# A change to a kernel

A Trainium2 kernel in Tile. Each change is traced through the code before it is run; then its result is given, and at the end why.

## The inputs

The reference program's inputs, by name, type and shape:

~~~text
x: float32 [16, 192, 32, 32]
L0_conv_ln_w: float32 [192]
L0_conv_ln_b: float32 [192]
L0_conv_w_up: float32 [192, 768]
L0_conv_b_up: float32 [768]
L0_conv_conv_k: float32 [384, 4]
L0_conv_conv_b: float32 [384]
L0_conv_w_q: float32 [384, 384]
L0_conv_w_k: float32 [384, 384]
L0_conv_w_i: float32 [1152, 12]
L0_conv_b_i: float32 [12]
L0_conv_w_f: float32 [1152, 12]
L0_conv_b_f: float32 [12]
L0_conv_skip: float32 [384]
L0_conv_mh_w: float32 [384]
L0_conv_mh_b: float32 [384]
L0_conv_w_down: float32 [384, 192]
L0_conv_b_down: float32 [192]
L0_conv_w_lin: float32 [192, 192]
L0_conv_b_lin: float32 [192]
L0_conv_conv2_w: float32 [192, 192, 3, 3]
L0_conv_conv2_b: float32 [192]
L0_conv_bn_g: float32 [192]
L0_conv_bn_b: float32 [192]
L1_conv_norm_w: float32 [192]
L1_conv_norm_b: float32 [192]
L1_conv_skip_scale: float32 [1]
L1_conv_in_proj_w: float32 [768, 192]
L1_conv_conv_w: float32 [384, 4]
L1_conv_conv_b: float32 [384]
L1_conv_x_proj_w: float32 [44, 384]
L1_conv_dt_proj_w: float32 [384, 12]
L1_conv_dt_proj_b: float32 [384]
L1_conv_A_log: float32 [384, 16]
L1_conv_D: float32 [384]
L1_conv_out_proj_w: float32 [192, 384]
L1_conv_proj_w: float32 [192, 192]
L1_conv_proj_b: float32 [192]
L2_conv_w: float32 [192, 1, 3, 3]
L2_conv_b: float32 [192]
L2_conv_gamma: float32 [192]
L2_conv_beta: float32 [192]
L3_conv_W_in: float32 [192, 768]
L3_conv_b_in: float32 [768]
L3_conv_conv_w: float32 [384, 1, 4, 4]
L3_conv_conv_b: float32 [384]
L3_conv_x_proj_w: float32 [4, 44, 384]
L3_conv_dt_proj_w: float32 [4, 384, 12]
L3_conv_dt_proj_b: float32 [4, 384]
L3_conv_A_log: float32 [4, 384, 16]
L3_conv_Ds: float32 [4, 384]
L3_conv_ln_g: float32 [384]
L3_conv_ln_b: float32 [384]
L3_conv_W_out: float32 [384, 192]
L3_conv_b_out: float32 [192]
L3_conv_dw_w: float32 [192, 1, 3, 3]
L3_conv_dw_b: float32 [192]
L3_conv_bn_g: float32 [192]
L3_conv_bn_b: float32 [192]
L3_conv_bn_mean: float32 [192]
L3_conv_bn_var: float32 [192]
L3_conv_pw_w: float32 [192, 192]
L3_conv_pw_b: float32 [192]
L3_conv_r_w: float32 [2, 192]
L3_conv_r_b: float32 [2]
~~~

## The kernel

This version passes the check below. Parts that the changes do not touch are left out, as marked.

~~~python
import math
import numpy as np
import concourse.bacc as bacc
import concourse.bass as bass
import concourse.tile as tile
from concourse import mybir
from concourse.bass_utils import run_bass_kernel_spmd
F32 = mybir.dt.float32
AF = mybir.ActivationFunctionType
ALU = mybir.AluOpType
AX = mybir.AxisListType
PSUM = bass.MemoryType.PSUM
DRAM = bass.MemoryType.DRAM
ADD, SUB, MUL, MAX, MIN, POW = ALU.add, ALU.subtract, ALU.mult, ALU.max, ALU.min, ALU.pow
C = 192
HP = 96
DI = 384
S = 1024
W = 32
NH, DH = 12, 32
NS, RK = 16, 12
XD = RK + 2 * NS
U = 512
NCH = U // 128
EPS = 1e-5
LNEXP = "natural_log_exp_and_others"
class Pack:
    def __init__(self, parts):
        self.parts, self.cols, self.at = parts, [], {}
    def add(self, name, a):
        a = np.asarray(a, np.float32)
        self.at[name] = (sum(c.shape[1] for c in self.cols), a.shape[1])
        self.cols.append(a)
    def vec(self, name, v):
        v = np.asarray(v, np.float32)
        v = v.reshape(v.shape[0], -1)
        n = v.shape[0] // self.parts
        v = v.reshape(n, self.parts, -1).transpose(1, 0, 2).reshape(self.parts, -1)
        self.add(name, v)
    def array(self):
        return np.ascontiguousarray(np.concatenate(self.cols, axis=1))
# ... lines 42 to 72 left out
def taps(w):
    c, n, m = w.shape
    return np.asarray(w, np.float32).reshape(c // 32, 32, n, m).transpose(1, 3, 0, 2).reshape(32 * m, -1)
# ... lines 76 to 103 left out
    def in96(w):
        return w.reshape(2, HP, -1).transpose(1, 0, 2)
    def in128(w):
        return w.reshape(w.shape[0] // 128, 128, -1).transpose(1, 0, 2)
    def dt_rows(w, b):
        o = np.zeros((64, DI), np.float32)
        o[:RK], o[XD] = w.T, b
        return o
    def pair(f, *v):
        rows = [np.concatenate([f(*(x[k] for x in v)), f(*(x[k + 2] for x in v))]) for k in range(2)]
        return np.stack(rows, 1)[: 64 + XD + 1]
    def x_rows(w):
        return np.concatenate([w, np.zeros((64 - XD, DI), np.float32)])
# ... lines 117 to 150 left out
def halves(n=S, step=512):
    return [slice(i, i + step) for i in range(0, n, step)]
def lag(n):
    for _ in range(n):
        yield
def finish(steps):
    for _ in steps:
        pass
class Side:
    def __init__(self):
        self.tasks, self.counts = [], {}
    def add(self, kind, steps, start, end):
        self.tasks.append([kind, steps, start, end, 0])
# ... lines 164 to 178 left out
    def close(self):
        self.tick(float("inf"))
class Chunk:
    def __init__(self, unit, c, g):
        self.unit, self.c, self.g = unit, c, g
        self.tok = slice(c * 128, c * 128 + 128)
class Unit:
    def __init__(self, b, half, colmajor, rev, carry_in, carry_out):
        self.b, self.half, self.colmajor, self.rev = b, half, colmajor, rev
        self.carry_in, self.carry_out = carry_in, carry_out
        self.c, self.ready = {}, False
class Program:
    def __init__(self, tc, ins, out, at):
        self.tc, self.nc, self.ins, self.out = tc, tc.nc, ins, out
        self.at96, self.at128, self.atc, self.atc0 = at
        self.nb = ins["x"].shape[0]
    def v96(self, name, i=0, n=1):
        o = self.at96[name][0]
        return self.p96[:, o + i : o + i + n]
    def v128(self, name, i=0, n=1):
        o = self.at128[name][0]
        return self.p128[:, o + i : o + i + n]
    def k(self, name, parts=128):
        o, n = self.atc[name]
        return self.const[:parts, o : o + n]
    def k0(self, name, parts=128):
        o, n = self.atc0[name]
        return self.const0[:parts, o : o + n]
    def load(self, pool, name, shape):
        t = pool.tile(shape, F32, name=name)
        src = self.ins[name]
        if len(shape) > 3:
            src = src.rearrange("p a (b c) -> p a b c", b=shape[2])
        self.nc.sync.dma_start(t, src)
        return t
    def pow_mhalf(self, v):
        p, n = v.shape
        self.nc.gpsimd.tensor_tensor(v, v, self.k("mhalf", p)[:, :n], POW)
    def run(self):
        tc, nc = self.tc, self.nc
        with tc.tile_pool(name="const", bufs=1) as cp, tc.tile_pool(name="scratch", bufs=1, space=DRAM) as dp:
            self.p96 = self.load(cp, "p96", list(self.ins["p96"].shape))
            self.p128 = self.load(cp, "p128", list(self.ins["p128"].shape))
            self.const = self.load(cp, "const", list(self.ins["const"].shape))
            self.y0 = dp.tile([self.nb, HP, 2, S], F32, name="y0")
            self.x2 = dp.tile([self.nb, HP, 2, S], F32, name="x2")
            self.y2 = dp.tile([self.nb, HP, 2, S], F32, name="y2")
            self.x3 = dp.tile([self.nb, HP, 2, S], F32, name="x3d")
            self.x1 = dp.tile([self.nb, HP, 2, S], F32, name="x1d")
            self.xf1 = dp.tile([self.nb, HP, 2, S], F32, name="xf1d")
            self.sz3 = dp.tile([2, 2, 128, 3, 512], F32, name="sz3")
            self.bn0 = cp.tile([HP, 2, 2], F32, name="bn0")
            self.bn2 = cp.tile([HP, 2, 2], F32, name="bn2")
# ... lines 232 to 234 left out
    def batch_norm(self, pool, g, b, into):
        nc = self.nc
        for m in range(2):
            mv = pool.tile([HP, 2], F32, name="bnmv")
            nc.vector.bn_aggr(mv, self.stats[:, m].rearrange("p a b -> p (a b)"))
            r = pool.tile([HP, 1], F32, name="bnr")
            nc.vector.tensor_scalar(r, mv[:, 1:2], EPS, None, ADD)
            self.pow_mhalf(r)
            nc.vector.tensor_tensor(into[:, m, 0:1], r, self.v96(g, m), MUL)
            t = pool.tile([HP, 1], F32, name="bnt")
            nc.vector.tensor_tensor(t, mv[:, 0:1], into[:, m, 0:1], MUL)
            nc.vector.tensor_tensor(into[:, m, 1:2], self.v96(b, m), t, SUB)
    def group_norm(self, pool, psum, x):
        nc = self.nc
        st = pool.tile([HP, 2, 2, 6], F32, name="gnst")
        mv = pool.tile([HP, 2, 2], F32, name="gnmv")
# ... lines 251 to 254 left out
        ps = psum.tile([128, 512], F32, name="mm")
        nc.tensor.matmul(ps[:HP, :2], self.k("group", HP), mv[:, :, 0], start=True, stop=True)
        mean = pool.tile([HP, 2], F32, name="gnmean")
        nc.vector.tensor_copy(mean, ps[:HP, :2])
        d = pool.tile([HP, 2], F32, name="gnd")
        nc.vector.tensor_tensor(d, mv[:, :, 0], mean, SUB)
        q = pool.tile([HP, 2], F32, name="gnq")
        nc.vector.tensor_tensor(q, d, d, MUL)
        nc.vector.tensor_tensor(q, q, mv[:, :, 1], ADD)
        ps = psum.tile([128, 512], F32, name="mm")
        nc.tensor.matmul(ps[:HP, :2], self.k("group", HP), q, start=True, stop=True)
        r = pool.tile([HP, 2], F32, name="gnr")
        nc.vector.tensor_scalar(r, ps[:HP, :2], EPS, None, ADD)
        self.pow_mhalf(r)
        return mean, r, d
    def layer_norm(self, pool, psum, xs, outs, ones, p, n):
        nc = self.nc
        mean = psum.tile([128, 512], F32, name="mm")
# ... lines 273 to 276 left out
        var = psum.tile([128, 512], F32, name="mm")
        for i, o in enumerate(outs):
            sq = pool.tile([128, 512], F32, name="lnsq", bufs=1)
            nc.scalar.activation(sq[:p, :n], o, AF.Square)
            nc.tensor.matmul(var[:p, :n], ones, sq[:p, :n], start=i == 0, stop=i == len(xs) - 1)
        r = pool.tile([128, 512], F32, name="lnr", bufs=1)
# ... lines 283 to 286 left out
    def bank(self, psum, name="mm"):
        return psum.tile([128, 512], F32, name=name, bufs=1)
    def group_norm_slices(self, pool, psum, x):
        nc = self.nc
        st = pool.tile([HP, 2, 2, 6], F32, name="gnst")
        mv = pool.tile([HP, 2, 2], F32, name="gnmv")
        for m in range(2):
            for i, h in enumerate(halves()):
                nc.vector.bn_stats(st[:, m, i], x[:, m, h])
            yield
        for m in range(2):
            nc.vector.bn_aggr(mv[:, m], st[:, m].rearrange("p a b -> p (a b)"))
        yield from lag(2)
        ps = self.bank(psum)
        nc.tensor.matmul(ps[:HP, :2], self.k("group", HP), mv[:, :, 0], start=True, stop=True)
        yield
        mean = pool.tile([HP, 2], F32, name="gnmean")
        nc.vector.tensor_copy(mean, ps[:HP, :2])
        d = pool.tile([HP, 2], F32, name="gnd")
        nc.vector.tensor_tensor(d, mv[:, :, 0], mean, SUB)
        q = pool.tile([HP, 2], F32, name="gnq")
        nc.vector.tensor_tensor(q, d, d, MUL)
        nc.vector.tensor_tensor(q, q, mv[:, :, 1], ADD)
        yield from lag(2)
        ps = self.bank(psum)
        nc.tensor.matmul(ps[:HP, :2], self.k("group", HP), q, start=True, stop=True)
        yield
        r = pool.tile([HP, 2], F32, name="gnr")
        nc.vector.tensor_scalar(r, ps[:HP, :2], EPS, None, ADD)
        self.pow_mhalf(r)
        yield from lag(2)
        return mean, r, d
    def layer_norm_slices(self, pool, psum, xs, outs, ones, p, n):
# ... lines 320 to 328 left out
        for i, o in enumerate(outs):
            sq = pool.tile([128, 512], F32, name="lnsq", bufs=1)
# ... lines 331 to 334 left out
        r = pool.tile([128, 512], F32, name="lnr", bufs=1)
# ... lines 336 to 341 left out
    def layer0(self):
        tc = self.tc
        with (
            tc.tile_pool(name="w0", bufs=1) as wp,
            tc.tile_pool(name="s0", bufs=2) as sp,
            tc.tile_pool(name="b0", bufs=2) as bp,
            tc.tile_pool(name="d0", bufs=3, space=DRAM) as dp,
            tc.tile_pool(name="ps0", bufs=2, space=PSUM) as psum,
        ):
            self.layer0_weights(wp, bp, psum)
            self.stats = wp.tile([HP, 2, 2 * self.nb, 6], F32, name="stats")
# ... lines 353 to 373 left out
    def layer0_weights(self, wp, bp, psum):
        nc = self.nc
        self.const0 = self.load(wp, "const0", list(self.ins["const0"].shape))
        self.w_up = self.load(wp, "w0_up", [HP, 2, 2 * DI])
        self.w_q = self.load(wp, "w0_q", [128, 3, DI])
# ... lines 379 to 383 left out
        self.b_up = wp.tile([128, 6], F32, name="b_up")
        ps = psum.tile([128, 512], F32, name="mm")
# ... lines 386 to 394 left out
        self.w_g = wp.tile([128, 3, 44], F32, name="w_g")
        qt = bp.tile([128, 3, U], F32, name="q")[:, :, :DI]
        kt = bp.tile([128, 3, U], F32, name="k")[:, :, :DI]
        nc.sync.dma_start(qt, self.ins["w0_qt"])
        nc.sync.dma_start(kt, self.ins["w0_kt"])
        for c in range(3):
            ps = psum.tile([128, 512], F32, name="mm")
# ... lines 402 to 409 left out
        for i in range(2):
            v1 = wp.tile([128, NH, DH + 1], F32, name=f"v1{i}")
            nc.vector.memset(v1, 1.0)
            yp = wp.tile([HP, 2, W + 2, W + 2], F32, name=f"ypad{i}")
# ... lines 414 to 416 left out
    def layer0_conv2(self, b, part, bp, psum):
# ... lines 418 to 420 left out
        ps = psum.tile([128, 512], F32, name="conv", bufs=1)
# ... lines 422 to 430 left out
        y = bp.tile([HP, 512], F32, name="y", bufs=1)
# ... lines 432 to 434 left out
    def layer0_front(self, i, sp, bp, dp, psum):
# ... lines 436 to 439 left out
        if first:
            x = self.image[b] = bp.tile([HP, 2, S], F32, name="x", bufs=1)
# ... lines 442 to 449 left out
        xn = bp.tile([HP, 2, U], F32, name="xn", bufs=1)
# ... lines 451 to 455 left out
        xin = bp.tile([128, 3, U + 3], F32, name="xin")
# ... lines 457 to 460 left out
        xact = bp.tile([128, 3, U], F32, name="xact")
        sz = bp.tile([128, 3, U], F32, name="sz")
        for t in range(6):
            ps = psum.tile([128, 512], F32, name="mm")
# ... lines 465 to 480 left out
        xl = bp.tile([HP, 2, U], F32, name="xl")
        for m in range(2):
            ps = psum.tile([128, 512], F32, name="mm")
# ... lines 484 to 496 left out
        for w, name, scale in ((self.w_q, "q", 1.0), (self.w_k, "k", DH**-0.5)):
            o = unit[name] = bp.tile([128, 3, U], F32, name=name)
            for t in range(3):
                ps = psum.tile([128, 512], F32, name="mm")
# ... lines 501 to 521 left out
    def layer0_gates(self, unit, carry, sp, dp, psum):
        nc = self.nc
        ps = psum.tile([128, 512], F32, name="mm")
# ... lines 525 to 529 left out
        u = sp.tile([NH, U], F32, name="ug", bufs=1)
        nc.vector.tensor_scalar(u, ps[:NH], self.v128("0gates", 0)[:NH], None, ADD)
        f = sp.tile([NH, U], F32, name="fg", bufs=1)
        nc.vector.tensor_copy(f, ps[32:44])
        bf = self.v128("0gates", 1)[:NH]
        a = sp.tile([NH, U], F32, name="ag", bufs=1)
# ... lines 536 to 541 left out
        m = sp.tile([NH, U + 1], F32, name="mg", bufs=1)
# ... lines 543 to 547 left out
        unit["m"] = sp.tile([NH, 1], F32, name="mend")
        nc.vector.tensor_copy(unit["m"], m[:, U : U + 1])
        s = sp.tile([NH, U], F32, name="sg", bufs=1)
        nc.vector.tensor_tensor_scan(s, self.k0("reset", NH), f, 0.0, MUL, ADD)
        nc.vector.tensor_tensor(u, u, s, SUB)
        a = sp.tile([NH, U], F32, name="ag", bufs=1)
        nc.vector.tensor_tensor(a, s, m[:, 1:], SUB)
        unit["u"] = u
        unit["row"] = dp.tile([NH, U], F32, name="row")
        nc.sync.dma_start(unit["row"], a)
        yield
        w = unit["w"] = sp.tile([NH, NCH, 128], F32, name="wg", bufs=1)
# ... lines 560 to 565 left out
    def layer0_decays(self, unit, sp, psum):
        nc = self.nc
        ps = psum.tile([128, 512], F32, name="mm")
# ... lines 569 to 579 left out
        uw = unit["uw"] = sp.tile([128, NCH, 2, NH], F32, name="uw")
        nc.vector.tensor_copy(uw, ps[:, :n].rearrange("p (c j h) -> p c j h", c=NCH, j=2))
        dec = unit["dec"] = sp.tile([128, 3, NCH], F32, name="dec")
        nc.vector.tensor_copy(dec, ps[:, n : n + 3 * NCH].rearrange("p (g c) -> p g c", g=3))
    def layer0_weigh(self, k, bp):
        nc = self.nc
        e = k.e = bp.tile([128, NH, 128], F32, name="e")
        nc.sync.dma_start(e, k.unit["row"][:, k.tok].partition_broadcast(128))
        nc.gpsimd.tensor_tensor(e, e, self.k0("mask")[:, None, :].to_broadcast([128, NH, 128]), ADD)
        nc.gpsimd.tensor_tensor(e, e, k.unit["uw"][:, k.c, 0][:, :, None].to_broadcast([128, NH, 128]), ADD)
        nc.scalar.activation(e, e, AF.Exp)
    def layer0_scores(self, k, bp, psum):
        nc = self.nc
        q, k_, xin = k.unit["q"], k.unit["k"], k.unit["xin"]
        k.s = [psum.tile([128, 3, 128], F32, name="s", bufs=4) for _ in range(4)]
# ... lines 595 to 599 left out
        k.kt = bp.tile([128, DI], F32, name="kt")
        ps = psum.tile([128, 512], F32, name="mm")
# ... lines 602 to 605 left out
        ps = psum.tile([128, 512], F32, name="mm")
# ... lines 607 to 612 left out
    def layer0_step(self, g, n, chunks, sp, bp, psum):
        nc = self.nc
        k, new = chunks.get(g), None
        last = chunks.pop(g - 2, None)
# ... lines 617 to 619 left out
        if k:
            ev = k.e.rearrange("p (i j) t -> p j i t", j=4)
            p = []
            for j in range(4):
                p.append(bp.tile([128, 3, 128], F32, name="p", bufs=3))
                nc.vector.tensor_tensor(p[j], k.s[j], ev[:, j], MUL)
            vr = bp.tile([128, NH, DH + 1], F32, name="vr", bufs=1)
# ... lines 627 to 635 left out
            if g % (S // 128):
                it = psum.tile([128, 512], F32, name="mm")
# ... lines 638 to 642 left out
                h = bp.tile([128, NH, DH + 1], F32, name="h")
# ... lines 644 to 647 left out
            num = psum.tile([128, NH, DH + 1], F32, name="num", bufs=1)
# ... lines 649 to 651 left out
            if it is None:
                h = bp.tile([128, NH, DH + 1], F32, name="h")
# ... lines 654 to 667 left out
    def layer0_state(self, k, vr, last, bp, psum):
        nc = self.nc
        ps = psum.tile([128, 512], F32, name="mm")
# ... lines 671 to 675 left out
        new = k.state = bp.tile([128, 3, 132], F32, name="state")
# ... lines 677 to 680 left out
        if last is not None:
            for i in range(3):
                nc.vector.scalar_tensor_tensor(
                    new[:, i], last.state[:, i], k.unit["dec"][:, i, k.c : k.c + 1], new[:, i], MUL, ADD
                )
    def layer0_norm(self, k, h, sp, bp):
        nc = self.nc
        x = h[:, :, :DH]
        mean = sp.tile([128, NH], F32, name="mhm")
        nc.vector.tensor_reduce(mean, x, AX.X, ADD)
        nc.vector.tensor_scalar(mean, mean, 1.0 / DH, None, MUL)
        hs = k.hs = bp.tile([128, NH, DH], F32, name="hs")
        nc.gpsimd.tensor_tensor(hs, x, mean[:, :, None].to_broadcast([128, NH, DH]), SUB)
        sq = bp.tile([128, NH, DH], F32, name="sq", bufs=1)
        nc.scalar.activation(sq, hs, AF.Square)
        d = sp.tile([128, NH], F32, name="den")
        nc.vector.tensor_tensor(d, h[:, :, DH], h[:, :, DH], MUL)
        nc.vector.tensor_scalar(d, d, 1.0, EPS, MAX, MUL)
        var = sp.tile([128, NH], F32, name="mhv")
# ... lines 700 to 704 left out
    def layer0_output(self, k, bp, psum):
        nc = self.nc
        if k.c == 0:
            k.unit["ht"] = bp.tile([128, 3, U], F32, name="ht", bufs=1)
        ht = k.unit["ht"][:, :, k.tok]
        ps = psum.tile([128, 512], F32, name="mm")
# ... lines 711 to 718 left out
    def layer0_down(self, unit, psum):
# ... lines 720 to 723 left out
        for m in range(2):
            ps = psum.tile([128, 512], F32, name="mm")
# ... lines 726 to 734 left out
    def scan_rows(self, seen, w_x, n, bp, dp, psum):
# ... lines 736 to 742 left out
        dbl = bp.tile([m, 512], F32, name="dbl", bufs=n)
        nc.scalar.activation(dbl, ps[:m], AF.Identity, bias=self.k("ones_row", m))
        row = dp.tile([n, NS, 512], F32, name="row", bufs=5)
# ... lines 746 to 752 left out
        bt = bp.tile([128, 4, n, NS], F32, name="bt", bufs=4)
# ... lines 754 to 758 left out
    def scan_prep(self, u, rows, q, xc, xt, new, w_dt, bp, psum):
# ... lines 760 to 764 left out
        u.dt = bp.tile([128, 3, 512], F32, name="dt")
        for t in range(3):
            ps = self.bank(psum, "mp")
            nc.tensor.matmul(ps, w_dt[:, t * 128 : (t + 1) * 128], dbl, start=True, stop=True)
            yield from lag(2)
            e = bp.tile([128, 512], F32, name="lnsq", bufs=1)
# ... lines 771 to 775 left out
        u.ut = bp.tile([128, 4, DI], F32, name="ut")
        flat, xflat = u.ut.rearrange("p c d -> p (c d)"), xt.rearrange("p c d -> p (c d)")
        blocks = [divmod(i, 3) for i in range(12)]
        if new:
# ... lines 780 to 788 left out
        for j in range(3):
# ... lines 790 to 795 left out
            yield
        u.ready = True
    def scan_run(self, units, side, bp, psum):
        nc = self.nc
        ident = self.k("ident")
        steps = [(u, n) for u in units for n in range(NS)]
        xbt, xb, da, h = {}, {}, {}, {}
        last = []
        def in_order(ins):
            if last:
                self.tc.add_manual_dep(
                    ins.ins, last.pop(), mybir.DependencyInfo(mybir.DependencyClass.NoSync, mybir.DependencyReason.DATA)
                )
            last.append(ins.ins.name)
        def times_b(i):
            if i >= len(steps):
                return
            u, n = steps[i]
            assert u.ready
            t = xbt[i] = bp.tile([128, 4, DI], F32, name="xbt")
            for c in range(4):
                b = u.bt[:, c, n : n + 1]
                if c == 3 and n % 2:
                    nc.gpsimd.tensor_scalar(t[:, c], u.ut[:, c], b, None, MUL)
                else:
                    nc.scalar.activation(t[:, c], u.ut[:, c], AF.Copy, scale=b)
            c_n = u.c[n] = bp.tile([128, 512], F32, name="cb", bufs=4)
            nc.sync.dma_start(c_n, u.row[n : n + 1, :].partition_broadcast(128))
        def decay(i, t):
            if i >= len(steps):
                return
            u, n = steps[i]
            da[i, t] = bp.tile([128, 512], F32, name="da", bufs=5)
            nc.scalar.activation(da[i, t], u.dt[:, t], AF.Exp, scale=u.neg_a(t, n))
        def turn(i, t):
            if i >= len(steps):
                return
            xb[i, t] = psum.tile([128, 512], F32, name="xb", bufs=3)
            for c in range(4):
                in_order(nc.tensor.transpose(
                    xb[i, t][:, c * 128 : (c + 1) * 128], xbt[i][:, c, t * 128 : (t + 1) * 128], ident
                ))
        def scan(i, t):
            u, n = steps[i]
            first = u.carry_in is None
            if t == 0:
                h[i] = bp.tile([128, 3, 512], F32, name="h", bufs=4)
            hv, dv, xv = h[i][:, t], da.pop((i, t)), xb.pop((i, t))
            if u.rev:
                hv, dv, xv = hv[:, ::-1], dv[:, ::-1], xv[:, ::-1]
            nc.vector.tensor_tensor_scan(hv, dv, xv, 0.0 if first else u.carry_in[:, n, t : t + 1], MUL, ADD)
        def times_c(i):
            u, n = steps[i]
            if u.carry_out is not None:
                end = 0 if u.rev else 511
                nc.gpsimd.tensor_copy(u.carry_out[:, n], h[i][:, :, end])
            nc.gpsimd.tensor_tensor(h[i], h[i], u.c.pop(n)[:, None, :].to_broadcast([128, 3, 512]), MUL)
        def total(i, part):
            if i < 0:
                return
            u, n = steps[i]
            if n == 0 and part == 0:
                u.y = psum.tile([128, 12, 128], F32, name="y", bufs=1)
            for j in range(4 * part, 4 * part + 4):
                c, t = divmod(j, 3)
                in_order(nc.tensor.matmul(
                    u.y[:, j], h[i][:, t, c * 128 : (c + 1) * 128], ident, is_transpose=True,
                    start=n == 0 and j % 4 == 0, stop=n == NS - 1, skip_group_check=True,
                ))
            if part == 2:
                h.pop(i)
                if n == NS - 1:
                    u.finish(u.y.rearrange("p a b -> p (a b)"))
# ... lines 869 to 889 left out
    def add_sum(self, t, y):
        for h in halves(4 * DI):
            self.nc.vector.tensor_tensor(t[:, h], t[:, h], y[:, h], ADD)
    def skip(self, d, x, into):
        self.nc.gpsimd.tensor_tensor(into, x, d[:, None, :].to_broadcast([128, 4, DI]), MUL)
        yield
    def untranspose(self, y, t, ps):
        for c in range(4):
            self.nc.tensor.transpose(
                ps[:, c * 128 : (c + 1) * 128], y[:, c, t * 128 : (t + 1) * 128], self.k("ident")
            )
    def layer12(self):
        tc = self.tc
        with (
            tc.tile_pool(name="w1", bufs=1) as wp,
            tc.tile_pool(name="s1", bufs=2) as sp,
            tc.tile_pool(name="b1", bufs=2) as bp,
            tc.tile_pool(name="d1", bufs=3, space=DRAM) as dp,
            tc.tile_pool(name="ps1", bufs=2, space=PSUM) as psum,
        ):
            self.layer1_weights(wp, dp, psum)
            self.rep = 18 * (W + 2), 8
            self.stats = wp.tile([HP, 2, 2 * self.nb, 6], F32, name="stats")
            self.image = {b: {} for b in range(self.nb)}
            side, units = Side(), []
            w_x = [self.w_x[:, t] for t in range(3)]
            def prep(u):
                u.xt = bp.tile([128, 4, DI], F32, name="xtok", bufs=1)
                xc = self.image[u.b]["xc"]
                rows = yield from self.scan_rows(xc[:, :, 512 * u.half : 512 * u.half + 512], w_x, 1, bp, dp, psum)
                yield from self.scan_prep(u, rows, 0, xc, u.xt, True, self.w_dt, bp, psum)
            def skip(u):
                u.sum = bp.tile([128, 4, DI], F32, name="ysum", bufs=1)
                yield from self.skip(self.d, u.xt, u.sum)
            carry = [wp.tile([128, NS, 3], F32, name=f"carry{i}") for i in range(2)]
            for b in range(self.nb):
                for half in range(2):
                    c = carry[b % 2]
                    u = Unit(b, half, False, False, c if half else None, None if half else c)
                    u.neg_a = lambda t, n: self.neg_a[:, t * NS + n : t * NS + n + 1]
                    u.finish = lambda y, u=u: self.add_sum(u.sum.rearrange("p c d -> p (c d)"), y)
                    units.append(u)
            for b in range(self.nb):
                at = 2 * NS * b
                if b:
                    side.add("gate", self.layer1_gated(units[2 * b - 1], psum), at + 2, at + 3.6)
                    side.add("out", self.layer1_out(b - 1, bp, psum), at + 3.6, at + 6)
                side.add("skip", skip(units[2 * b]), at + 3.8, at + 4)
                side.add("prep", prep(units[2 * b + 1]), at + 4, at + 14)
                side.add("silu", self.layer1_gate(b, bp, psum), at + 6, at + 9)
                if b:
                    side.add("tail", self.layer12_tail(b - 1, sp, bp, dp, psum), at + 9, at + 13.5)
                if b + 1 < self.nb:
                    side.add("front", self.layer1_front(b + 1, sp, bp, psum), at + 13.5, at + 17.5)
                    side.add("conv", self.layer1_conv(b + 1, bp, psum), at + 17.5, at + 22.4)
                side.add("gate", self.layer1_gated(units[2 * b], psum), at + 18, at + 20)
                side.add("skip", skip(units[2 * b + 1]), at + 20, at + 20.2)
                if b + 1 < self.nb:
                    side.add("prep", prep(units[2 * b + 2]), at + 22.5, at + 29.5)
                if b:
                    side.add("local", self.layer2(b - 1, bp, psum), at + 23, at + 31)
            finish(self.layer1_front(0, sp, bp, psum))
            finish(self.layer1_conv(0, bp, psum))
            finish(prep(units[0]))
            self.scan_run(units, side, bp, psum)
            b = self.nb - 1
            finish(self.layer1_gated(units[-1], psum))
            finish(self.layer1_out(b, bp, psum))
            finish(self.layer12_tail(b, sp, bp, dp, psum))
            finish(self.layer2(b, bp, psum))
            self.batch_norm(sp, "2gamma", "2beta", self.bn2)
    def layer1_gated(self, u, psum):
        sz = self.image[u.b]["sz"]
        h = slice(512 * u.half, 512 * u.half + 512)
        for t in range(3):
            ps = self.bank(psum, "mp")
            self.untranspose(u.sum, t, ps)
            yield
            self.nc.vector.tensor_tensor(sz[:, t, h], sz[:, t, h], ps, MUL)
            yield
    def tap_blocks(self, pool, name, vec, bufs=None):
        p, n = vec.shape
        t = pool.tile([p, n, 32], F32, name=name, bufs=bufs)
        self.nc.gpsimd.tensor_tensor(
            t, self.k(f"eye{p // 32}", p)[:, None, :].to_broadcast([p, n, 32]), vec[:, :, None].to_broadcast([p, n, 32]), MUL
        )
        return t
    def replicas(self, bp, src, at, taps, n):
        tiles = []
        pitch = src.shape[1]
        for g in range(src.shape[0] // 32):
            t = bp.tile([128, self.rep[0]], F32, name="rep", bufs=self.rep[1])
            rows = bass.AP(src.tensor, src.offset + 32 * g * pitch + at, [[pitch, 32], [1, taps], [1, n]])
            self.nc.sync.dma_start(t[: 32 * taps, :n], rows)
            tiles.append(t[: 32 * taps])
        return tiles
    def depthwise(self, ps, blocks, reps, side):
        width = W + side - 1
        for r in range(side):
            for g, rep in enumerate(reps):
                seen = rep[:, : (15 + side) * width].rearrange("p (a b) -> p a b", b=width)[:, r : r + 16, :W]
                self.nc.tensor.matmul(
                    ps[32 * g : 32 * g + 32], blocks[:, g * side + r], seen,
                    start=r == 0, stop=r == side - 1, skip_group_check=True,
                )
            yield
    def fold_norm(self, wp, psum, w, m_tiles, bias_in, bias, wname, bname, name):
        nc = self.nc
        p = w.shape[2] // m_tiles
        t = wp.tile([p, m_tiles], F32, name=name)
# ... lines 1000 to 1012 left out
    def layer1_weights(self, wp, dp, psum):
        nc = self.nc
        self.w_in = self.load(wp, "w1_in", [HP, 2, 2 * DI])
        self.w_x = self.load(wp, "w1_x", [128, 3, XD + 1])
        self.w_dt = self.load(wp, "w1_dt", [XD + 1, DI])
        self.w_out = self.load(wp, "w1_out", [128, 3, C])
        self.w_proj = self.load(wp, "w1_proj", [HP, 2, C])
        self.b_in = self.fold_norm(wp, psum, self.w_in, 6, None, None, "1norm_w", "1norm_b", "b_in")
        self.b_proj = self.fold_norm(
            wp, psum, self.w_proj, 2, None, self.v96("1proj_b", 0, 2), "1norm_w", "1norm_b", "b_proj"
        )
        self.neg_a = wp.tile([128, 3 * NS], F32, name="neg_a")
        nc.scalar.activation(self.neg_a, self.v128("1A_log", 0, 3 * NS), AF.Exp)
        nc.vector.tensor_scalar(self.neg_a, self.neg_a, -1.0, None, MUL)
        self.d = wp.tile([128, DI], F32, name="d")
        nc.sync.dma_start(self.d, self.ins["d1"].partition_broadcast(128))
        self.t_conv = self.tap_blocks(wp, "t_conv", self.v128("1conv_r", 0, 12))
        self.t_dw = self.tap_blocks(wp, "t_dw", self.v96("2w_r", 0, 18))
        self.xin = [[dp.tile([128, 3 + S], F32, name=f"xin{i}{t}", bufs=1) for t in range(3)] for i in range(2)]
        zeros = wp.tile([128, 3], F32, name="zeros")
# ... lines 1033 to 1035 left out
        t = wp.tile([HP, 2, W + 2, W + 2], F32, name="xpad")
        nc.gpsimd.memset(t, 0.0)
        self.xpad = t
    def layer1_front(self, b, sp, bp, psum):
        nc = self.nc
        x = bp.tile([HP, 2, S], F32, name="x1", bufs=1)
        nc.sync.dma_start(x, self.ins["x"][b].rearrange("(m p) t -> p m t", p=HP))
        xf = bp.tile([HP, 2, S], F32, name="xf", bufs=1)
        nc.sync.dma_start(xf, self.y0[b])
        yield from lag(4)
        for m in range(2):
            for h in halves():
                ps = self.bank(psum)
                nc.scalar.activation(
                    xf[:, m, h], xf[:, m, h], AF.Identity, bias=self.bn0[:, m, 1:2], scale=self.bn0[:, m, 0:1]
                )
                nc.vector.scalar_tensor_tensor(ps[:HP], xf[:, m, h], 0.01, xf[:, m, h], MUL, MAX)
                nc.vector.tensor_tensor(x[:, m, h], x[:, m, h], ps[:HP], ADD)
                yield
        nc.sync.dma_start(self.x1[b], x)
        mean, r, _ = yield from self.group_norm_slices(sp, psum, x)
        for m in range(2):
            nc.vector.tensor_scalar(xf[:, m], x[:, m], mean[:, m : m + 1], r[:, m : m + 1], SUB, MUL)
        nc.sync.dma_start(self.xf1[b], xf)
        yield
        xn = x
        for h in halves():
            yield from self.layer_norm_slices(
                bp, psum, [xf[:, m, h] for m in range(2)], [xn[:, m, h] for m in range(2)],
                self.k("ones192", HP), HP, 512,
            )
        for t in range(3):
            for h in halves():
                ps = self.bank(psum)
                for m in range(2):
                    nc.tensor.matmul(
                        ps, self.w_in[:, m, t * 128 : (t + 1) * 128], xn[:, m, h], start=m == 0, stop=m == 1
                    )
                yield from lag(2)
                o = bp.tile([128, 512], F32, name="o")
                nc.scalar.activation(o, ps, AF.Identity, bias=self.b_in[:, t : t + 1])
                nc.sync.dma_start(self.xin[b % 2][t][:, 3 + h.start : 3 + h.stop], o)
                yield
        self.image[b]["xn"] = xn
    def layer1_conv(self, b, bp, psum):
        nc = self.nc
        xc = self.image[b]["xc"] = bp.tile([128, 3, S], F32, name="xc", bufs=1)
        parts = [(t, h) for t in range(3) for h in halves()]
        def load(t, h):
            return self.replicas(bp, self.xin[b % 2][t], h.start, 4, 512)
        reps = load(*parts[0])
        yield
        for i, (t, h) in enumerate(parts):
            ahead = load(*parts[i + 1]) if i < 5 else None
            yield from lag(6)
            ps = self.bank(psum)
            for g, rep in enumerate(reps):
                nc.tensor.matmul(
                    ps[32 * g : 32 * g + 32], self.t_conv[:, 4 * t + g], rep[:, :512],
                    start=True, stop=True, skip_group_check=True,
                )
            reps = ahead
            yield from lag(2)
            nc.vector.tensor_scalar(xc[:, t, h], ps, self.v128("1conv_b", t), None, ADD)
        yield
        self.silu(xc)
        yield
    def silu(self, x):
        self.nc.scalar.activation(x, x, AF.Silu)
        self.tc.keep_in_program_order(self.nc.scalar.preload_act_table_set(LNEXP))
    def layer1_gate(self, b, bp, psum):
        nc = self.nc
        xn = self.image[b]["xn"]
        assert b == 0 or "sz" not in self.image[b - 1]
        sz = bp.tile([128, 3, S], F32, name="sz", bufs=1)
        self.image[b]["sz"] = sz
        for t in range(3):
            for h in halves():
                ps = self.bank(psum)
                for m in range(2):
                    nc.tensor.matmul(
                        ps, self.w_in[:, m, DI + t * 128 : DI + (t + 1) * 128], xn[:, m, h], start=m == 0, stop=m == 1
                    )
                yield
                nc.vector.tensor_scalar(sz[:, t, h], ps, self.b_in[:, t + 3 : t + 4], None, ADD)
                yield
        self.silu(sz)
        yield
    def layer1_out(self, b, bp, psum):
        nc = self.nc
        sz = self.image[b].pop("sz")
        x = self.image[b]["xt"] = bp.tile([HP, 2, S], F32, name="xt", bufs=1)
        nc.sync.dma_start(x, self.xf1[b])
        yield
        for h in halves():
            for m in range(2):
                ps = self.bank(psum)
                for t in range(3):
                    nc.tensor.matmul(
                        ps[:HP], self.w_out[:, t, m * HP : (m + 1) * HP], sz[:, t, h], start=t == 0, stop=t == 2
                    )
                yield
                nc.vector.scalar_tensor_tensor(
                    x[:, m, h], x[:, m, h], self.v96("1skip_scale"), ps[:HP], MUL, ADD
                )
                yield
    def layer12_tail(self, b, sp, bp, dp, psum):
        nc = self.nc
        x = self.image[b]["xt"]
        for h in halves():
            o = []
            for m in range(2):
                o.append(bp.tile([128, 512], F32, name="o"))
# ... lines 1149 to 1175 left out
        xr = self.image[b]["xr"] = dp.tile([2, HP, (W + 2) ** 2], F32, name="xr2")
        nc.sync.dma_start(xr.rearrange("m p t -> p m t"), self.xpad.rearrange("p m a b -> p m (a b)"))
    def layer2(self, b, bp, psum):
        nc = self.nc
        xr = self.image.pop(b)["xr"]
        parts = [(m, i) for m in range(2) for i in range(2)]
        def load(m, i):
            return self.replicas(bp, xr[m], 16 * i * (W + 2), 3, 18 * (W + 2) - 2)
        reps = load(*parts[0])
        yield
        for j, (m, i) in enumerate(parts):
            ahead = load(*parts[j + 1]) if j < 3 else None
            yield from lag(6)
            ps = self.bank(psum)
# ... lines 1190 to 1192 left out
            y2 = bp.tile([128, 512], F32, name="o")[:HP]
# ... lines 1194 to 1198 left out
    def layer3(self):
        tc = self.tc
        with (
            tc.tile_pool(name="w3", bufs=1) as wp,
            tc.tile_pool(name="s3", bufs=2) as sp,
            tc.tile_pool(name="b3", bufs=2) as bp,
            tc.tile_pool(name="d3", bufs=3, space=DRAM) as dp,
            tc.tile_pool(name="ps3", bufs=2, space=PSUM) as psum,
        ):
            self.layer3_weights(wp, bp, dp)
            self.rep = 19 * (W + 3), 4
            self.image = {}
            side, units = Side(), []
            carry = [wp.tile([128, NS, 3], F32, name=f"carry{i}") for i in range(2)]
            for b in range(self.nb):
                for k in (0, 2, 1, 3):
                    rev = k >= 2
                    for j in range(2):
                        c = carry[len(units) // 2 % 2]
                        u = Unit(b, j ^ rev, k % 2 == 1, rev, c if j else None, None if j else c)
                        u.k = k
                        u.neg_a = lambda t, n, k=k: self.neg_a[:, (t * 4 + k) * NS + n : (t * 4 + k) * NS + n + 1]
                        u.finish = lambda y, u=u: self.layer3_sum(u, y, bp)
                        units.append(u)
            def prep(u):
                im = self.image[u.b]
                pair, q = u.k % 2, u.k // 2
                if u.k < 2 and u.half == 0:
                    im["xtok"] = bp.tile([128, 8, DI], F32, name="xtok", bufs=1)
                    if u.k == 0:
                        im["xrows"] = dp.tile([S, DI], F32, name="xrows")
                    else:
                        for c in range(8):
                            self.nc.sync.dma_start(
                                im["xtok"][:, c],
                                im["xrows"].rearrange("(h w) d -> w h d", w=W)[4 * c : 4 * c + 4],
                            )
                xt = im["xtok"][:, 4 * u.half : 4 * u.half + 4]
                if u.k < 2:
                    seen = im["xc"].rearrange("p t (h w) -> p t w h" if u.colmajor else "p t (h w) -> p t h w", w=W)
                    im["rows", u.half] = yield from self.scan_rows(
                        seen[:, :, 16 * u.half : 16 * u.half + 16, :],
                        [self.w_x[:, t, pair] for t in range(3)], 2, bp, dp, psum,
                    )
                yield from self.scan_prep(
                    u, im["rows", u.half], q, im["xc"], xt, u.k == 0,
                    self.w_dt[64 * q : 64 * q + XD + 1, pair], bp, psum,
                )
                if u.k == 0:
                    self.nc.sync.dma_start(
                        im["xrows"][512 * u.half : 512 * u.half + 512].rearrange("(c p) d -> p c d", p=128), xt
                    )
            def skip(b):
                im = self.image[b]
                im["sum"] = bp.tile([128, 8, DI], F32, name="ysum", bufs=1)
                for i in range(2):
                    c = slice(4 * i, 4 * i + 4)
                    yield from self.skip(self.d, im["xtok"][:, c], im["sum"][:, c])
            for b in range(self.nb):
# ... lines 1258 to 1264 left out
                for j in range(1, 8):
                    side.add("prep", prep(units[8 * b + j]), at + 16 * j - 15, at + 16 * j - 3)
                if b + 1 < self.nb:
                    side.add("front", self.layer3_front(b + 1, sp, bp, dp, psum), at + 36.5, at + 43)
# ... lines 1269 to 1272 left out
                if b + 1 < self.nb:
                    side.add("prep", prep(units[8 * b + 8]), at + 113, at + 125)
            finish(self.layer3_front(0, sp, bp, dp, psum))
            finish(self.layer3_xc(0, bp, dp, psum))
            finish(prep(units[0]))
            self.scan_run(units, side, bp, psum)
            finish(self.layer3_columns(self.nb - 1, psum))
            finish(self.layer3_tail(self.nb - 1, bp, psum))
    def layer3_sum(self, u, y, bp):
        im = self.image[u.b]
        if u.k == 1 and u.half == 0:
            im["sum"] = bp.tile([128, 8, DI], F32, name="ysum", bufs=1)
        t = im["sum"][:, 4 * u.half : 4 * u.half + 4].rearrange("p c d -> p (c d)")
        if u.k == 1:
            self.nc.scalar.copy(t, y)
        else:
            self.add_sum(t, y)
    def layer3_rows(self, b, bp, psum):
        im = self.image[b]
        v = im["v"] = bp.tile([128, 3, S], F32, name="v", bufs=1)
        for t in range(3):
            for i, h in enumerate(halves()):
                ps = self.bank(psum)
                self.untranspose(im["sum"][:, 4 * i : 4 * i + 4], t, ps)
                yield from lag(2)
                self.nc.scalar.copy(v[:, t, h], ps)
                yield
    def layer3_columns(self, b, psum):
        im = self.image[b]
        v = im["v"].rearrange("p t (h w) -> p t w h", w=W)
        for t in range(3):
            for i in range(2):
                ps = self.bank(psum)
                self.untranspose(im["sum"][:, 4 * i : 4 * i + 4], t, ps)
                yield
                o = v[:, t, 16 * i : 16 * i + 16]
                self.nc.vector.tensor_tensor(o, o, ps.rearrange("p (w h) -> p w h", h=W), ADD)
                yield
    def layer3_weights(self, wp, bp, dp):
        nc = self.nc
        self.w_in = self.load(wp, "w3_in", [HP, 2, 2 * DI])
        self.w_x = self.load(wp, "w3_x", [128, 3, 2, 64 + XD + 1])
        self.w_dt = wp.tile([64 + XD + 1, 2, DI], F32, name="w3_dt")
        nc.sync.dma_start(self.w_dt, self.ins["w3_dt"].rearrange("p (k d) -> p k d", k=2))
        self.w_out = self.load(wp, "w3_out", [128, 3, C])
        self.w_pw = self.load(wp, "w3_pw", [HP, 2, C])
        self.neg_a = wp.tile([128, 12 * NS], F32, name="neg_a3")
        nc.scalar.activation(self.neg_a, self.v128("3A_log", 0, 12 * NS), AF.Exp)
        nc.vector.tensor_scalar(self.neg_a, self.neg_a, -1.0, None, MUL)
        self.d = wp.tile([128, DI], F32, name="d3")
        ds = bp.tile([128, 3, 512], F32, name="tmp", bufs=1).rearrange("p a b -> p (a b)")
        nc.sync.dma_start(ds, self.ins["d3"].partition_broadcast(128))
        nc.vector.tensor_reduce(self.d, ds.rearrange("p (k d) -> p d k", k=4), AX.X, ADD)
        self.t_conv = dp.tile([3, 128, 16, 32], F32, name="t_conv3", bufs=1)
# ... lines 1327 to 1330 left out
        self.l_bn = wp.tile([HP, 2, 2], F32, name="l_bn")
# ... lines 1332 to 1338 left out
        self.xin = wp.tile([128, W + 3, W + 3], F32, name="xin3")
        nc.gpsimd.memset(self.xin, 0.0)
        self.xpad = wp.tile([HP, 2, W + 2, W + 2], F32, name="xpad3")
        nc.gpsimd.memset(self.xpad, 0.0)
    def layer3_front(self, b, sp, bp, dp, psum):
        nc = self.nc
        xpad = self.xpad
        x = bp.tile([HP, 2, S], F32, name="x3", bufs=1)
        nc.sync.dma_start(x, self.x2[b])
        for m in range(2):
            y2 = bp.tile([128, 3, 512], F32, name="tmp", bufs=1).rearrange("p a b -> p (a b)")[:HP, :S]
            nc.sync.dma_start(y2, self.y2[b, :, m])
            yield from lag(4)
            for h in halves():
                ps = self.bank(psum)[:HP]
                nc.scalar.activation(ps, y2[:, h], AF.Relu, bias=self.bn2[:, m, 1:2], scale=self.bn2[:, m, 0:1])
                yield
                nc.vector.scalar_tensor_tensor(x[:, m, h], ps, 6.0, x[:, m, h], MIN, ADD)
                yield
        mean, r, d = yield from self.group_norm_slices(sp, psum, x)
        for m in range(2):
            nc.vector.tensor_scalar(
                xpad[:, m, 1 : 1 + W, 1 : 1 + W], x[:, m].rearrange("p (a b) -> p a b", b=W),
                mean[:, m : m + 1], r[:, m : m + 1], SUB, MUL,
            )
        yield
        xr = dp.tile([2, HP, (W + 2) ** 2], F32, name="xr2")
        nc.sync.dma_start(xr.rearrange("m p t -> p m t"), xpad.rearrange("p m a b -> p m (a b)"))
        self.image[b] = {"norm": (d, r), "x": x, "xr": xr}
    def layer3_local(self, b, sp, bp, psum):
# ... lines 1369 to 1373 left out
        wb = sp.tile([HP, 2], F32, name="wb")
# ... lines 1375 to 1377 left out
        for i in range(2):
            sz = bp.tile([128, 3, 512], F32, name="tmp", bufs=1)
# ... lines 1380 to 1392 left out
        for i, h in enumerate(halves()):
            l = bp.tile([128, 3, 512], F32, name="tmp", bufs=1)[:HP]
# ... lines 1395 to 1417 left out
    def layer3_xc(self, b, bp, dp, psum):
        nc = self.nc
        xpad, xin = self.xpad, self.xin
        xc = self.image[b]["xc"] = bp.tile([128, 3, S], F32, name="xc", bufs=1)
        scratch = {}
        def project(t):
            for i in range(2):
                ps = self.bank(psum)
                for m in range(2):
                    nc.tensor.matmul(
                        ps, self.w_in[:, m, t * 128 : (t + 1) * 128],
                        xpad[:, m, 1 + 16 * i : 17 + 16 * i, 1 : 1 + W], start=m == 0, stop=m == 1,
                    )
                yield from lag(2)
                nc.scalar.activation(
                    xin[:, 1 + 16 * i : 17 + 16 * i, 1 : 1 + W], ps.rearrange("p (a b) -> p a b", b=W),
                    AF.Identity, bias=self.v128("3b_in", t),
                )
                yield
            scratch[t] = dp.tile([128, (W + 3) ** 2], F32, name="xr")
            nc.sync.dma_start(scratch[t], xin.rearrange("p a b -> p (a b)"))
        yield from project(0)
        for t in range(3):
            blocks = bp.tile([128, 16, 32], F32, name="taps", bufs=1)
            nc.sync.dma_start(blocks, self.t_conv[t])
            for i, h in enumerate(halves()):
                reps = self.replicas(bp, scratch[t], 16 * i * (W + 3), 4, 19 * (W + 3) - 3)
                if i == 0 and t < 2:
                    yield from project(t + 1)
                yield from lag(4 if i == 0 and t < 2 else 10)
                ps = self.bank(psum)
                yield from self.depthwise(ps, blocks, reps, 4)
                yield
                nc.vector.tensor_scalar(xc[:, t, h], ps, self.v128("3conv_b", t), None, ADD)
        yield
        self.silu(xc)
        yield
    def layer3_tail(self, b, bp, psum):
        nc = self.nc
        im = self.image.pop(b)
        wts, v = im["wts"], im["v"]
        for i, h in enumerate(halves()):
            sz = bp.tile([128, 3, 512], F32, name="tmp", bufs=1)
            nc.sync.dma_start(sz, self.sz3[b % 2, i])
            vs = [v[:, t, h] for t in range(3)]
            yield from self.layer_norm_slices(bp, psum, vs, vs, self.k("ones384"), 128, 512)
            for t in range(3):
                nc.scalar.activation(
                    v[:, t, h], v[:, t, h], AF.Identity, bias=self.v128("3ln_b", t), scale=self.v128("3ln_g", t)
                )
            yield
            nc.gpsimd.tensor_tensor(v[:, :, h], v[:, :, h], sz, MUL)
            yield
        for m in range(2):
            for h in halves():
                x = bp.tile([HP, 512], F32, name="xt")
                nc.sync.dma_start(x, self.x3[b, :, m, h])
                yield from lag(3)
                ps = self.bank(psum)
                for t in range(3):
                    nc.tensor.matmul(
                        ps[:HP], self.w_out[:, t, m * HP : (m + 1) * HP], v[:, t, h], start=t == 0, stop=t == 2
                    )
                yield
                nc.vector.scalar_tensor_tensor(x, ps[:HP], wts[:, 0:1], x, MUL, ADD)
                nc.sync.dma_start(self.out[b, m * HP : (m + 1) * HP, h], x)
                yield
    def router(self, sp, psum, d, r):
        nc = self.nc
        xm = sp.tile([HP, 2], F32, name="xm")
        nc.vector.tensor_tensor(xm, d, r, MUL)
        wide = sp.tile([HP, 2, HP], F32, name="wide", bufs=1)
# ... lines 1490 to 1496 left out
        e = sp.tile([HP, 2], F32, name="re")
        nc.vector.tensor_tensor(e, ps[:HP, :2], self.v96("3r_b", 0, 2), ADD)
        top = sp.tile([HP, 1], F32, name="rt")
# ... lines 1500 to 1509 left out
def kernel(**inputs):
    inputs = {k: np.asarray(v) for k, v in inputs.items()}
    arrays, *at = lay_out(inputs)
    nc = bacc.Bacc("TRN2", target_bir_lowering=False, num_devices=1)
    ins = {
        k: nc.dram_tensor(k, a.shape, mybir.dt.from_np(a.dtype), kind="ExternalInput").ap()
# ... lines 1516 to 1518 left out
    out = nc.dram_tensor("out", arrays["x"].shape, F32, kind="ExternalOutput").ap()
    with tile.TileContext(nc) as tc:
        Program(tc, ins, out, at).run()
    got = run_bass_kernel_spmd(nc, [arrays], core_ids=[0])
    return np.asarray(got.results[0]["out"]).reshape(shape)
~~~

## The check

Each version is built for the chip and then run in the instruction-level simulator with its race detector on. The run must end, and the outputs must be finite and agree with the reference within bounds. A version can fail by a data race, a semaphore race, a deadlock, NaN or inf, wrong values, a read of memory that it has not written, or a refusal by the build. The simulator fills memory that was never written with NaN and refuses most reads of bytes that still belong to an earlier tile. Tile gives a tile its slot at its first write; tiles of one tag take their slots in the order in which the code first writes them, while other ready work may be reordered; a deadlock over slots is found when the kernel is built.

## Change 1, to the kernel above

~~~diff
--- before.py
+++ after.py
@@ -1,3 +1,4 @@
+import contextlib
 import math
 import numpy as np
 import concourse.bacc as bacc
@@ -284,6 +285,14 @@
         nc.scalar.activation(var[:p, :n], r[:p, :n], AF.Exp, scale=-0.5)
         for o in outs:
             nc.vector.tensor_tensor(o, o, var[:p, :n], MUL)
+    text_order = False
+    @contextlib.contextmanager
+    def in_text_order(self):
+        e = mybir.EngineType
+        with self.tc.manual_schedule(engines={e.PE, e.Activation, e.DVE, e.Pool, e.SP}):
+            self.text_order = True
+            yield
+            self.text_order = False
     def bank(self, psum, name="mm"):
         return psum.tile([128, 512], F32, name=name, bufs=1)
     def group_norm_slices(self, pool, psum, x):
@@ -767,7 +776,7 @@
             ps = self.bank(psum, "mp")
             nc.tensor.matmul(ps, w_dt[:, t * 128 : (t + 1) * 128], dbl, start=True, stop=True)
             yield from lag(2)
-            e = bp.tile([128, 512], F32, name="lnsq", bufs=1)
+            e = bp.tile([128, 512], F32, name="sp", bufs=1)
             nc.scalar.activation(e, ps, AF.Abs)
             nc.scalar.activation(e, e, AF.Exp, scale=-1.0)
             nc.scalar.activation(e, e, AF.Ln, bias=self.k("one"))
@@ -800,13 +809,6 @@
         ident = self.k("ident")
         steps = [(u, n) for u in units for n in range(NS)]
         xbt, xb, da, h = {}, {}, {}, {}
-        last = []
-        def in_order(ins):
-            if last:
-                self.tc.add_manual_dep(
-                    ins.ins, last.pop(), mybir.DependencyInfo(mybir.DependencyClass.NoSync, mybir.DependencyReason.DATA)
-                )
-            last.append(ins.ins.name)
         def times_b(i):
             if i >= len(steps):
                 return
@@ -832,9 +834,9 @@
                 return
             xb[i, t] = psum.tile([128, 512], F32, name="xb", bufs=3)
             for c in range(4):
-                in_order(nc.tensor.transpose(
+                nc.tensor.transpose(
                     xb[i, t][:, c * 128 : (c + 1) * 128], xbt[i][:, c, t * 128 : (t + 1) * 128], ident
-                ))
+                )
         def scan(i, t):
             u, n = steps[i]
             first = u.carry_in is None
@@ -858,10 +860,10 @@
                 u.y = psum.tile([128, 12, 128], F32, name="y", bufs=1)
             for j in range(4 * part, 4 * part + 4):
                 c, t = divmod(j, 3)
-                in_order(nc.tensor.matmul(
+                nc.tensor.matmul(
                     u.y[:, j], h[i][:, t, c * 128 : (c + 1) * 128], ident, is_transpose=True,
                     start=n == 0 and j % 4 == 0, stop=n == NS - 1, skip_group_check=True,
-                ))
+                )
             if part == 2:
                 h.pop(i)
                 if n == NS - 1:
@@ -951,7 +953,8 @@
             finish(self.layer1_front(0, sp, bp, psum))
             finish(self.layer1_conv(0, bp, psum))
             finish(prep(units[0]))
-            self.scan_run(units, side, bp, psum)
+            with self.in_text_order():
+                self.scan_run(units, side, bp, psum)
             b = self.nb - 1
             finish(self.layer1_gated(units[-1], psum))
             finish(self.layer1_out(b, bp, psum))
@@ -1102,7 +1105,9 @@
         yield
     def silu(self, x):
         self.nc.scalar.activation(x, x, AF.Silu)
-        self.tc.keep_in_program_order(self.nc.scalar.preload_act_table_set(LNEXP))
+        load = self.nc.scalar.preload_act_table_set(LNEXP)
+        if not self.text_order:
+            self.tc.keep_in_program_order(load)
     def layer1_gate(self, b, bp, psum):
         nc = self.nc
         xn = self.image[b]["xn"]
@@ -1275,7 +1280,8 @@
             finish(self.layer3_front(0, sp, bp, dp, psum))
             finish(self.layer3_xc(0, bp, dp, psum))
             finish(prep(units[0]))
-            self.scan_run(units, side, bp, psum)
+            with self.in_text_order():
+                self.scan_run(units, side, bp, psum)
             finish(self.layer3_columns(self.nb - 1, psum))
             finish(self.layer3_tail(self.nb - 1, bp, psum))
     def layer3_sum(self, u, y, bp):
@@ -1470,7 +1476,7 @@
             yield
         for m in range(2):
             for h in halves():
-                x = bp.tile([HP, 512], F32, name="xt")
+                x = bp.tile([HP, 512], F32, name="xt", bufs=1)
                 nc.sync.dma_start(x, self.x3[b, :, m, h])
                 yield from lag(3)
                 ps = self.bank(psum)
~~~

### Trace

1. Hunks in order.
 - Import of `contextlib`.
 - A class flag `text_order` and a context manager `in_text_order` that opens `tc.manual_schedule` for PE, Activation, DVE, Pool and SP.
 - In `scan_prep`, tile `e` moves from tag `lnsq` to a new tag `sp`, bufs=1, 2048 bytes.
 - In `scan_run`, `in_order` and its NoSync chain go away around `turn` and `total`.
 - Both `scan_run` calls are wrapped.
 - `silu` calls `keep_in_program_order` only outside the wrapped region.
 - In `layer3_tail`, tag `xt` goes from 2 slots to 1.

2. Flag and names. `in_text_order` sets the instance flag, yields once and clears it. Side tasks are generators advanced inside `scan_run`, so their `silu` sees True. The ones run by `finish(...)` before the block see False and keep their old pin. The import closes the decorator. How `manual_schedule` works inside is not shown. Its use and name indicate that the listed engines issue in the written order.

3. The new tag. Does any reader still expect `lnsq`? The Abs, Exp and Ln calls use the variable `e`, whose first write is `nc.scalar.activation(e, ps, AF.Abs)`, before the Exp reads it. In layer 1, prep runs from at+4 to at+14, the tail from at+9 to at+13.5 and front from at+13.5. The last two may hold `lnsq` across a yield in `layer_norm_slices`. Under a fixed order, one shared slot could have made a write wait for a read that is written later. With `sp`, only preps compete: 4–14 and 22.5–29.5 in layer 1, 16j-15 to 16j-3 in layer 3. They do not overlap.

4. Space in layer 3: +2048 for `sp` and -2048 for one `xt` slot of 512 fp32. The net change is zero.

5. Space in layer 1, bytes per partition in `b1`: xtok and ysum 12288, x1 and xf 16384, o 4096, xc and sz 24576, xt 8192, rep 8·2448=19584, dt, ut and xbt 36864, cb 8192, da 10240, h 24576, lnsq, lnr, dbl and sp 8192, bt 1024. The sum is 174208. `w1` adds about 27.8 KB: w_in 6144, w_x 540, w_dt 1536, w_out 2304, w_proj 1536, d 1536, t_conv 1536, t_dw 2304, xpad 9248, carries 384, neg_a 192 and small items. That makes about 202000. The usable size is about 208 KiB, as the Trainium skill's SBUF page gives it. About 11 KB remains for `p96`, `p128`, `const` and small statistics. `const` holds ident, group and ones matrices, a few hundred columns each row, and `p128` at least 192+48 columns, so roughly 4 to 5 KB. The exact total cannot be formed because `lay_out` and some tiles are left out. The estimate fits.

6. The removed chain. It ordered PE transposes and `total` matmuls. Was it needed for the clears? At n=0 `start` is set for j=0, 4, 8. Each j covers 512 bytes, so j 0–3 fill bank 0, 4–7 bank 1 and 8–11 bank 2. If j=1 ran before j=0, the clear would drop its bit and n=1 would overwrite. The Trainium skill's PSUM page says such a clear covers the whole 2 KiB bank and that no error is raised. Both functions run only in the region where PE is listed, so j=0 is issued before j=1, and matmuls complete in program order by the TensorE page. The order that the chain gave is contained in the new one. It carried NoSync only, so no semaphore wait leaves with it.

7. The table load. `silu` issues Silu and then the preload of `LNEXP`. Can an Exp slip between them, or a later Silu precede the load? Activation is in the engine set, and both instructions are on that queue in text. Side tasks are cut only at `yield`, and none lies between the two calls. The pin is redundant there.

8. Slot cycles under strict order. The question for each tag is whether a new tile's first write stands in the text before an old tile's last access.
 - `mm`, layer 1: out 3.6–6, silu 6–9, tail 9–13.5, front 13.5–17.5, conv 17.5–22.4, local 23–31. The windows are disjoint.
 - `mp`: gate 2–3.6, prep 4–14, gate 18–20, prep 22.5–29.5. Disjoint.
 - `ysum`: gate of the previous unit ends at 3.6, skip writes from 3.8; gate of unit 2b ends at 20, the next skip starts at 20.
 - `xtok`: skip ends at 4, prep starts at 4; skip ends at 20.2, prep starts at 22.5.
 - `sz`: `layer1_out` reads until 6, `layer1_gate` writes from 6, and its assert demands the pop.
 - `xc`: prep reads until 14, conv writes after 17.5. `x1`: the gate's matmuls end by 9, front loads at 13.5.
 Touching bounds rest on `tick`, which is left out.

9. `rep` under in-order SP. `layer1_conv` trip 0: four tiles for part 0, then `ahead` takes the other four. Trip 1: `ahead` for part 2 needs part 0's slots, whose matmuls were written in trip 0. Last trip: no load. `layer2` holds 3+3 of 8. In `layer3_xc` there are 4 slots and each load follows the previous `depthwise`. Each such wait points backwards in the text.

10. Layer 3 tiles with long lives. `dbl` has 2 slots: units 0 and 1 fill them, the preps of units 2 and 3 read them until 45, unit 4's prep starts at 49. `bt` has 4 slots: units 0, 1, 4 and 5 fill them. By unit 8's prep at 113 the first is free: its last use is around step 64. `dt` and `ut` have 2 slots: unit j's prep starts at 16j-15, after the last step of unit j-2 at 16(j-1)-1. These hold in the written order.

11. `xt` with one slot in `layer3_tail`. Trip (0,0): load, lag, matmuls, in-place update, store to `out`. Trip (0,1): its load comes after that store in text, so it waits for the store's completion, which depends on nothing later. The same holds at (1,1). The cost is overlap only.

12. The scan's own rings: `xbt` 2, `da` 5, `xb` 3, `cb` 4, `h` 4, `y` 1. The `y` of the next unit is first written at n=0, part 0, after `u.finish` was called at part 2 of n=15, so it waits backwards. For the others the main loop of `scan_run` is left out, as are layer 3's side windows for rows, columns, tail, local and xc. An overlap of `mm` or `tmp` there could make a slot cycle under the fixed order; no printed line shows one.

13. Data ordering. The region changes issue order, while RAW, WAR and WAW waits still come from tile accesses. Reads across engines, such as `times_c` on Pool feeding `total` on PE, keep their semaphores. Nothing printed strips them, so a race has no source line.

14. Weighing. The riskiest point is a slot wait that points forward in the fixed order. The known candidate, shared `lnsq`, is closed by `name="sp"`, and the visible layer 1 windows close `mm` and `mp`. What remains is a build-time slot deadlock in unprinted layer 3 windows or rings, then the space of `w1` and `b1`. The forecast is that the version passes.

Verdict before the run: it passes the check (chance of passing: 82 in 100).

### Result

The version passed the check. It also gave the right result on a Trainium2 chip.

## Why change 1 passed

A near version deadlocked:

~~~text
DeadlockException: Deadlock detected!
Tile cb_60965 (needed by I-60966, InstDMACopy from kernel.py::825) is waiting for a slot of tag 'cb' (without tag= or offset=, a tile's tag is its name) of pool 'b3' (bufs=4); all of that tag's slots are held by cb_60747, cb_60805, cb_60859, cb_60906.
Tile lnsq_60787 (needed by I-60788, InstActivation from kernel.py::780) is waiting for a slot of tag 'lnsq' (without tag= or offset=, a tile's tag is its name) of pool 'b3' (bufs=1); all of that tag's slots are held by lnsq_60768.
If the tiles on a line above must be live at the same time, raise bufs= for their tag or give some of them another tag.
  line 1526, in kernel: with tile.TileContext(nc) as tc:
~~~

From that version to this one:

~~~diff
--- before.py
+++ after.py
@@ -777,5 +777,5 @@
             nc.tensor.matmul(ps, w_dt[:, t * 128 : (t + 1) * 128], dbl, start=True, stop=True)
             yield from lag(2)
-            e = bp.tile([128, 512], F32, name="lnsq", bufs=1)
+            e = bp.tile([128, 512], F32, name="sp", bufs=1)
             nc.scalar.activation(e, ps, AF.Abs)
             nc.scalar.activation(e, e, AF.Exp, scale=-1.0)
@@ -1477,5 +1477,5 @@
         for m in range(2):
             for h in halves():
-                x = bp.tile([HP, 512], F32, name="xt")
+                x = bp.tile([HP, 512], F32, name="xt", bufs=1)
                 nc.sync.dma_start(x, self.x3[b, :, m, h])
                 yield from lag(3)
~~~

The easiest place to break was a one-slot tag shared by two side tasks under a fixed issue order. Inside `in_text_order`, the listed engines appear to issue as written. A tile's first write that waits for a slot whose last read stands later in the text can therefore never start if that read is queued behind work that needs the write or what its engine issues after it.

The near version kept `e = bp.tile([128, 512], F32, name="lnsq", bufs=1)` in `scan_prep`. The other user of that tag printed for this pool is `sq` in `layer_norm_slices`, which `layer3_tail` runs; `layer3_local` is mostly left out. The message shows the wait: lnsq_60787, needed by an InstActivation, waits for the single slot of `lnsq` in pool `b3`, held by lnsq_60768. Counting from the near diff's header puts that activation at `nc.scalar.activation(e, ps, AF.Abs)`. The holder is likely a layer-norm `sq` whose reader comes after a yield; its owner is not named, and those lines and the tail's window are left out.

The `cb` line is likely the consequence: Activation stalls, the scans and `times_c` stop, and the four `cb` slots stay held.

`name="sp"` gives `e` its own slot. The other differing line, `bufs=1` on `xt`, only takes a slot away and pays for that space, so it cannot be what removed the deadlock. Only preps then compete for it, and their windows in layer 3, 16j-15 to 16j-3 and then 113 to 125, never overlap. The slot rule comes from the message and the check's description. The kernel before the change shared `lnsq` as well; there ready work could be reordered around the wait.

The trace in hindsight. Step 3 decided it: a shared `lnsq` could make a write wait for a read written later, and `sp` removes that. It worked the overlap out only for layer 1 (4–14 against 9–13.5), while the message places the deadlock in `b3`, layer 3.

The sums recount: 174208 bytes for `b1`, and a net change of zero in layer 3.

Step 2 assumed the behaviour of `manual_schedule` from its name. Step 5 guessed the size of the constants, and step 12 left the main loop of `scan_run` and layer 3's side windows open. The pass settles that the space suffices and that no slot cycle remains in the built program. The separate run on the chip gave the right result there.

To carry over. When a region is fixed to text order while generators are interleaved in it, check each tag shared by two generators for a tile held across a yield, and compare the windows in which the two run, in every layer that uses the helper.
